# A change to a kernel

A Trainium2 kernel in Tile. Each change is traced through the code before it is run; then its result is given, and at the end why.

## The inputs

From the reference program:

~~~python
kernel_name = 'mk_conv_attn_hybrid_d2_conv_nhwc256_8cb289'
~~~

The reference program's inputs, by name, type and shape:

~~~text
x: float32 [8, 32, 32, 256]
L0_conv_conv_w: float32 [3, 3, 256, 192]
L0_conv_conv_b: float32 [192]
L0_conv_qkv_w: float32 [256, 192]
L0_conv_qkv_b: float32 [192]
L0_conv_attn_w: float32 [64, 64]
L0_conv_attn_b: float32 [64]
L0_conv_key_rel_w: float32 [63, 8]
L0_conv_key_rel_h: float32 [63, 8]
L1_attn_W_q: float32 [256, 128]
L1_attn_W_k: float32 [256, 128]
L1_attn_W_v: float32 [256, 128]
L1_attn_W_o: float32 [128, 256]
L1_attn_b_o: float32 [256]
L1_ffn_Wr: float32 [256, 8]
L1_ffn_br: float32 [8]
L1_ffn_W1: float32 [8, 256, 512]
L1_ffn_b1: float32 [8, 512]
L1_ffn_W2: float32 [8, 512, 256]
L1_ffn_b2: float32 [8, 256]
L1_ffn_gamma: float32 [256]
L1_ffn_beta: float32 [256]
~~~

## The kernel

This version passes the check below. Parts that the changes do not touch are left out, as marked.

~~~python
import math
from contextlib import ExitStack
import concourse.bass as bass
import concourse.tile as tile
from concourse import mybir
from concourse._compat import with_exitstack
from concourse.masks import make_identity
FP = mybir.dt.float32
I32 = mybir.dt.int32
AF = mybir.ActivationFunctionType
ALU = mybir.AluOpType
AX = mybir.AxisListType
PSUM = bass.MemoryType.PSUM
P = 128
B, HH, WW, C = 8, 32, 32, 256
S = HH * WW
NT = S // P
KC = C // P
NH, DH, DK = 8, 8, 64
HG = 4
NG = NH // HG
CO = C - DK
U = 128
E, F = 8, 512
NF = F // P
TOPK = 2
IB = 256
NIB = IB // P
GSIZE = 8
@with_exitstack
def kernel_body(
    ctx: ExitStack,
    tc: tile.TileContext,
# ... lines 34 to 56 left out
):
# ... lines 58 to 60 left out
    const = ctx.enter_context(tc.tile_pool(name="const", bufs=1))
    keep = ctx.enter_context(tc.tile_pool(name="keep", bufs=1))
    mv2 = keep.tile([P, B, NT, 2], FP, tag="mv2", name="mv2")
    meanT = keep.tile([P, KC, B], FP, tag="meanT", name="meanT")
    dram = ctx.enter_context(tc.tile_pool(name="dram", bufs=1, space=bass.MemoryType.DRAM))
    Td = [dram.tile([P, NT, C], FP, tag=f"Td{b}", name=f"Td{b}") for b in range(B)]
    ident = const.tile([P, P], FP, tag="ident", name="ident")
    make_identity(nc, ident)
    ones = const.tile([P, P], FP, tag="ones", name="ones")
    nc.gpsimd.memset(ones, 1.0)
    def layer_stats(st, mv, n, eps):
        for i in range(n):
            nc.vector.bn_aggr(mv[:, i, :], st[:, i : i + 1, :])
        rs = mv[:, 0:n, 1:2]
        nc.vector.tensor_scalar(rs, rs, eps, None, ALU.add)
        nc.scalar.activation(rs, rs, AF.Sqrt)
        nc.vector.reciprocal(rs, rs)
    with ExitStack() as ph:
        wp = ph.enter_context(tc.tile_pool(name="wp", bufs=1))
        work = ph.enter_context(tc.tile_pool(name="work", bufs=1))
        drw = ph.enter_context(tc.tile_pool(name="drw", bufs=1, space=bass.MemoryType.DRAM))
        ps_lg = ph.enter_context(tc.tile_pool(name="ps_lg", bufs=2, space=PSUM))
        ps_st = ph.enter_context(tc.tile_pool(name="ps_st", bufs=3, space=PSUM))
        ps_po = ph.enter_context(tc.tile_pool(name="ps_po", bufs=1, space=PSUM))
        def load_image(b):
            t = work.tile([P, NT, C], FP, tag="T", name="T", bufs=2)
            nc.sync.dma_start(out=t, in_=xt[b].rearrange("(t p) c -> p t c", p=P))
            return t
        T = {0: load_image(0)}
        def lg_tile(name):
            return ps_lg.tile([P, 2, 512], FP, tag="lg", name=name)
        def st_tile(name):
            return ps_st.tile([P, 512], FP, tag="st", name=name)
        qkvw = wp.tile([P, KC, 3 * DK], FP, tag="qkvw", name="qkvw")
        nc.scalar.dma_start(out=qkvw, in_=qkv_w.rearrange("(k p) o -> p k o", p=P))
        convw = wp.tile([P, 9 * KC, CO], FP, tag="convw", name="convw")
        nc.scalar.dma_start(out=convw, in_=conv_w.rearrange("a b (k p) o -> p (a b k) o", p=P))
        kqb = wp.tile([P, 1], FP, tag="kqb", name="kqb")
        nc.sync.dma_start(out=kqb, in_=qkv_b[0 : 2 * DK].rearrange("(p o) -> p o", o=1))
        kqs = wp.tile([P, 1], FP, tag="kqs", name="kqs")
        nc.gpsimd.memset(kqs[0:DK, :], 1.0)
        nc.gpsimd.memset(kqs[DK : 2 * DK, :], DH**-0.5)
        kqbs = wp.tile([P, 1], FP, tag="kqbs", name="kqbs")
        nc.vector.tensor_tensor(kqbs, kqb, kqs, ALU.mult)
        vb = wp.tile([P, DK], FP, tag="vb", name="vb")
        nc.sync.dma_start(out=vb, in_=qkv_b[2 * DK :].partition_broadcast(P))
        l0b = wp.tile([P, 1, C], FP, tag="l0b", name="l0b")
        nc.sync.dma_start(out=l0b[:, 0, 0:CO], in_=conv_b.partition_broadcast(P))
        nc.sync.dma_start(out=l0b[:, 0, CO:C], in_=attn_b.partition_broadcast(P))
        aw = wp.tile([DK, DK], FP, tag="aw", name="aw")
        nc.sync.dma_start(out=aw, in_=attn_w)
        wqkv1 = wp.tile([P, 3, KC, U], FP, tag="wqkv1", name="wqkv1")
        for i, w in enumerate((w_q, w_k, w_v)):
            nc.sync.dma_start(out=wqkv1[:, i], in_=w.rearrange("(k p) u -> p k u", p=P))
        wo = wp.tile([U, C], FP, tag="wo", name="wo")
        nc.sync.dma_start(out=wo, in_=w_o)
        bo = wp.tile([P, 1, C], FP, tag="bo", name="bo")
        nc.sync.dma_start(out=bo[:, 0, :], in_=b_o.partition_broadcast(P))
        gsel = wp.tile([P, P // GSIZE], FP, tag="gsel", name="gsel")
        nc.vector.tensor_reduce(gsel, ident.rearrange("p (g d) -> p g d", d=GSIZE), AX.X, ALU.add)
        gavg = wp.tile([P, P // GSIZE, GSIZE], FP, tag="gavg", name="gavg")
# ... lines 122 to 125 left out
        esel = wp.tile([P, 32], FP, tag="esel", name="esel")
        nc.vector.tensor_reduce(esel, ident.rearrange("p (c r) -> p r c", r=32), AX.X, ALU.add)
        hsel = wp.tile([P, HG], FP, tag="hsel", name="hsel")
        nc.vector.tensor_reduce(hsel, esel.rearrange("p (h d) -> p h d", d=DH), AX.X, ALU.add)
        rel = []
        for n, table in (("h", key_rel_h), ("w", key_rel_w)):
            M = table.shape[0]
            raw = wp.tile([M, DH], FP, tag=f"raw{n}", name=f"raw{n}")
            nc.sync.dma_start(out=raw, in_=table)
            rep = work.tile([P, 2048], FP, tag="pt", name=f"rep{n}", bufs=4)[0:M, 0:P].rearrange(
# ... lines 136 to 140 left out
            if n == "h":
                bd = work.tile([P, 2048], FP, tag="pt", name="bdh", bufs=4)[:, 0 : M * HG]
                bd = bd.rearrange("p (m h) -> p m h", h=HG)
            else:
                bd = wp.tile([P, M, HG], FP, tag="bdw", name="bdw")
# ... lines 146 to 150 left out
        NM = 48
        reld = wp.tile([P, NM, 16, HG], FP, tag="reld", name="reld")
# ... lines 153 to 157 left out
        KM = []
        oh = wp.tile([P, 16 + DH], FP, tag="oh", name="oh")
# ... lines 160 to 162 left out
        for i in range(NG):
            km = wp.tile([P, 2, 4, P], FP, tag=f"km{i}", name=f"km{i}")
# ... lines 165 to 173 left out
        for i in range(2):
            mc = wp.tile([P, 4, 68], FP, tag=f"mcol{i}", name=f"mcol{i}")
            nc.gpsimd.memset(mc, 0.0)
            mcols.append(mc)
        tab = wp.tile([P, 1], FP, tag="tab", name="tab")
        v32 = wp.tile([P, NT, NH, 32], FP, tag="v32", name="v32")
        nc.gpsimd.memset(v32, 0.0)
        nc.gpsimd.memset(v32[:, :, :, DH : DH + 1], 1.0)
        gpad = wp.tile([P, 3, KC, HH + 2, WW], FP, tag="gpad", name="gpad")
        nc.gpsimd.memset(gpad, 0.0)
        gflat = gpad.rearrange("p s k h w -> p s k (h w)")
        def pt_tile(name):
            return work.tile([P, 2048], FP, tag="pt", name=name, bufs=4)
        def f_tile(name):
            return work.tile([P, 2, 4, 512], FP, tag="F", name=name, bufs=3)
        def norm_steps(b, held):
            both = f_tile("x").rearrange("p a e s -> p a (e s)")
            xT = both[:, 0].rearrange("p (k s) -> p k s", k=KC)
            st = work.tile([P, KC, 2, 6], FP, tag="gst", name="gst", bufs=2)
            mv = work.tile([P, KC, 2], FP, tag="gmv", name="gmv", bufs=2)
            for kc in range(KC):
                for q in range(2):
                    tp = st_tile("tpx").rearrange("p (j t) -> p j t", j=4)
                    for j in range(4):
                        nc.tensor.transpose(tp[:, j, :], T[b][:, q * 4 + j, kc * P : (kc + 1) * P], ident)
                    dst = xT[:, kc, q * 512 : (q + 1) * 512]
                    nc.vector.tensor_copy(dst, tp.rearrange("p j t -> p (j t)"))
                    nc.vector.bn_stats(st[:, kc, q, :], dst)
                    yield
                nc.vector.bn_aggr(mv[:, kc, :], st[:, kc].rearrange("p q s -> p (q s)"))
            nc.gpsimd.tensor_tensor(T[b], T[b], l0b.to_broadcast([P, NT, C]), ALU.add)
            mean, var = mv[:, :, 0:1], mv[:, :, 1:2]
            pm = st_tile("pm")
            nc.tensor.matmul(pm[:, 0:KC], lhsT=gavg, rhs=mv[:, :, 0], start=True, stop=True)
            gm = work.tile([P, KC, 1], FP, tag="gm", name="gm", bufs=2)
            nc.vector.tensor_copy(gm[:, :, 0], pm[:, 0:KC])
            dm = work.tile([P, KC, 1], FP, tag="dm", name="dm", bufs=2)
            nc.vector.tensor_tensor(dm, mean, gm, ALU.subtract)
            nc.vector.tensor_tensor(dm, dm, dm, ALU.mult)
            nc.vector.tensor_tensor(dm, dm, var, ALU.add)
            yield
            pv = st_tile("pv")
            nc.tensor.matmul(pv[:, 0:KC], lhsT=gavg, rhs=dm[:, :, 0], start=True, stop=True)
            gr = work.tile([P, KC], FP, tag="gr", name="gr", bufs=2)
            nc.vector.tensor_scalar(gr, pv[:, 0:KC], 1e-5, None, ALU.add)
            nc.scalar.activation(gr, gr, AF.Sqrt)
            nc.vector.reciprocal(gr, gr)
            for kc in range(KC):
                xv = xT[:, kc, :].rearrange("p (h w) -> p h w", w=WW)
                nc.vector.tensor_scalar(
                    gpad[:, 1, kc, 1 : HH + 1, :], xv, gm[:, kc, :], gr[:, kc : kc + 1], ALU.subtract, ALU.mult
                )
            xn = both[:, 1].rearrange("p (k j t) -> p k j t", k=KC, j=NT)
            for kc in range(KC):
                for a in range(2):
                    for e in range(4):
                        nc.gpsimd.tensor_copy(
                            xn[:, kc, a * 4 + e].rearrange("p (y x) -> p x y", y=8),
                            gpad[:, 1, kc, 1 + 16 * a : 17 + 16 * a, 8 * e : 8 * e + 8],
                        )
            for kc in range(KC):
                mid = gpad[:, 1, kc, 1 : HH + 1]
                nc.gpsimd.tensor_copy(gpad[:, 0, kc, 1 : HH + 1, 1:WW], mid[:, :, 0 : WW - 1])
                nc.gpsimd.tensor_copy(gpad[:, 2, kc, 1 : HH + 1, 0 : WW - 1], mid[:, :, 1:WW])
            held["xn"] = xn
            yield
        def input_steps(b, held):
            kq = work.tile([P, S], FP, tag="kq", name="kq")
            for q in range(2):
                pk = st_tile("pk")
                for kc in range(KC):
                    nc.tensor.matmul(
                        pk,
                        lhsT=qkvw[:, kc, 0 : 2 * DK],
                        rhs=gflat[:, 1, kc, WW + 512 * q : WW + 512 * (q + 1)],
                        start=kc == 0,
                        stop=kc == KC - 1,
                    )
                    yield 0.86
                qs = slice(DK, 2 * DK)
                nc.scalar.activation(
                    kq[qs, q * 512 : (q + 1) * 512], pk[qs], AF.Identity, bias=kqbs[qs], scale=kqs[qs]
                )
                nc.vector.tensor_scalar(
                    kq[0:DK, q * 512 : (q + 1) * 512].rearrange("p (e y x) -> p x e y", e=4, y=8),
                    pk[0:DK].rearrange("p (x e y) -> p x e y", e=4, y=8),
                    kqb[0:DK],
                    None,
                    ALU.add,
                )
            for g in range(NG):
                for a in range(2):
                    for hl in range(HG):
# ... lines 267 to 271 left out
                        )
            pv = st_tile("pvv").rearrange("p (j c) -> p j c", c=DK)
            for j in range(NT):
                for kc in range(KC):
                    nc.tensor.matmul(
                        pv[:, j, :],
                        lhsT=held["xn"][:, kc, j, :],
                        rhs=qkvw[:, kc, 2 * DK : 3 * DK],
                        start=kc == 0,
                        stop=kc == KC - 1,
                    )
                yield 0.43
            nc.vector.tensor_tensor(
                v32[:, :, :, 0:DH],
                pv.rearrange("p j (h d) -> p j h d", d=DH),
                vb.rearrange("p (h d) -> p h d", d=DH).unsqueeze(1).to_broadcast([P, NT, NH, DH]),
                ALU.add,
            )
            kqv = kq.rearrange("p (x y) -> p x y", y=WW)
            rh = [work.tile([P, S], FP, tag="rh", name="rh", bufs=2) for _ in range(NG)]
            rw = f_tile("rw").rearrange("p a e s -> p (a e s)")
            rw = [rw[:, g * S : (g + 1) * S] for g in range(NG)]
            rwd = [drw.tile([P, S], FP, tag="rwd", name="rwd", bufs=2 * NG) for _ in range(NG)]
            rwq = work.tile([P, NT, NG, P], FP, tag="rwq", name="rwq")
            held.update(kq=kq, rh=rh, rwd=rwd, rwq=rwq)
            for which in range(2):
                for half in range(2):
                    prs = lg_tile("prel")
                    for i in range(16):
                        a = half * 16 + i
                        for g in range(NG):
                            rows = slice(DK + 32 * g, DK + 32 * g + 32)
                            dst = prs[:, g, i * 32 : (i + 1) * 32]
                            if which == 0:
                                lhsT = bdw[rows, (WW - 1 - a) * HG : (2 * WW - 1 - a) * HG]
                                nc.tensor.matmul(dst, lhsT=lhsT, rhs=kqv[rows, :, a], start=True, stop=True)
                            else:
                                for k in range(2):
                                    nc.tensor.matmul(
                                        dst[64 * k : 64 * k + 64],
                                        lhsT=reld[rows, HH - 1 - a + 16 * k, :],
                                        rhs=kqv[rows, a, :],
                                        start=True,
                                        stop=True,
                                    )
                        if i % 4 == 3 and i < 15:
                            yield 0.7
                    for g in range(NG):
                        if which == 0:
                            dst = rw[g].rearrange("p (x y) -> p y x", y=WW)[:, half * 16 : half * 16 + 16, :]
                            src = prs[:, g, :].rearrange("p (y x) -> p y x", x=HH)
                        else:
                            dst, src = rh[g][:, half * 512 : (half + 1) * 512], prs[:, g, :]
                        if g == 0:
                            nc.vector.tensor_copy(dst, src)
                        else:
                            nc.scalar.copy(dst, src)
                    if which == 0 and half == 1:
                        for g in range(NG):
                            nc.sync.dma_start(out=rwd[g], in_=rw[g])
                    yield 0.7
            for t2 in range(NT // 2):
                tp = st_tile("tpw").rearrange("p (t g c) -> p t g c", t=2, g=NG)
                for i in range(2):
                    t = t2 * 2 + i
                    for g in range(NG):
                        nc.tensor.transpose(tp[:, i, g, :], rw[g][:, t * P : (t + 1) * P], ident)
                if t2 % 2:
                    nc.vector.tensor_copy(rwq[:, t2 * 2 : t2 * 2 + 2], tp)
                else:
                    nc.scalar.copy(rwq[:, t2 * 2 : t2 * 2 + 2], tp)
                yield 0.43
        def conv_steps(b):
            n = 9 * KC
            for t in range(NT):
                pc = st_tile("pc")
                for i in range(n):
                    tap, kc = divmod(i, KC)
                    dy, dx = divmod(tap, 3)
                    nc.tensor.matmul(
                        pc[:, 0:CO],
                        lhsT=gflat[:, dx, kc, t * P + dy * WW : (t + 1) * P + dy * WW],
                        rhs=convw[:, i, :],
                        start=i == 0,
                        stop=i == n - 1,
                    )
                    if i == n - 1:
                        nc.vector.tensor_tensor(T[b][:, t, 0:CO], pc[:, 0:CO], T[b][:, t, 0:CO], ALU.add)
                    yield
        class Unit:
            def __init__(self, n, kq, rh, rwd):
                self.g, self.half = divmod(n, 2)
                g, cols = self.g, slice(self.half * 512, self.half * 512 + 512)
                self.rh = rh[g][:, cols]
                self.F = f_tile("F")
                for a in range(2):
                    for hl in range(HG):
                        r = 32 * ((hl + 2 * a) % HG)
                        h = g * HG + hl
                        nc.sync.dma_start(
                            out=self.F[r : r + 16, a],
                            in_=rh[g][a * 64 + hl : a * 64 + 64 : HG, cols].unsqueeze(1).to_broadcast([16, 4, 512]),
                        )
                        nc.sync.dma_start(
                            out=self.F[r + 16 : r + 24, a],
                            in_=kq[DK + h * DH : DK + (h + 1) * DH, cols].unsqueeze(1).to_broadcast([DH, 4, 512]),
                        )
                for a in range(2):
                    for hl in range(HG):
                        r = 32 * ((hl + 2 * a) % HG)
                        nc.sync.dma_start(
                            out=self.F[r + 24 : r + 32, a],
                            in_=rwd[g].rearrange("(e j h) s -> h j e s", e=4, h=HG)[hl, :, :, cols],
                        )
                self.mx = work.tile([P, 4, HG], FP, tag="mx", name="mx", bufs=2)
                self.pts = {}
                self.po = None
            def score(self, n, rwq):
                i, hl = divmod(n, HG)
                if hl == 0:
                    self.my = work.tile([P, WW, HG], FP, tag="my", name="my", bufs=2)
# ... lines 393 to 411 left out
            def fold(self, n):
                mc = mcols[n % 2]
                for c in (0, 64):
                    nc.vector.tensor_scalar(mc[:, :, c : c + HG], self.mx, -1.0, None, ALU.mult)
                pm = st_tile("pmx")
                for i in range(4):
                    nc.tensor.transpose(pm[0:68, i * P : (i + 1) * P], mc[:, i, :], ident)
                mb = work.tile([P, 512], FP, tag="mb", name="mb")
                nc.vector.tensor_tensor(mb[0:68], pm[0:68], self.rh[0:68], ALU.add)
                F = self.F
                for a, r, c in ((0, slice(0, P, 32), slice(0, 4)), (1, slice(64, P, 32), slice(64, 66)), (1, slice(0, 64, 32), slice(66, 68))):
                    k = c.stop - c.start
                    nc.sync.dma_start(out=F[r, a], in_=mb[c].unsqueeze(1).to_broadcast([k, 4, 512]))
            def weigh(self, j, heads, tile):
                a, e = divmod(j, 4)
                if j not in self.pts:
                    self.pts[j] = pt_tile("PT").rearrange("p (h s) -> p h s", h=HG)
                st = tile("st")
                for i, hl in enumerate(heads):
                    r = 32 * ((hl + 2 * a) % HG)
                    nc.tensor.matmul(
                        st[:, i, :] if len(heads) > 1 else st,
                        lhsT=KM[self.g][r : r + 32, a, e, :],
                        rhs=self.F[r : r + 32, a, e, :],
                        start=True,
                        stop=True,
                    )
                hs = heads[0] if len(heads) == 1 else slice(heads[0], heads[-1] + 1, heads[1] - heads[0])
                nc.scalar.activation(self.pts[j][:, hs, :], st, AF.Exp)
            def gather(self, j, parts):
                if self.po is None:
                    self.po = ps_po.tile([P, 512], FP, tag="po", name="po")
                cols = slice(parts[0] * P, parts[-1] * P + P)
                for hl in range(HG):
                    nc.tensor.matmul(
                        self.po[32 * hl : 32 * hl + 32, cols],
                        lhsT=v32[:, j, self.g * HG + hl, :],
                        rhs=self.pts[j][:, hl, cols],
                        start=j == 0,
                        stop=j == NT - 1 and parts[-1] == 3,
                    )
                if parts[-1] == 3:
                    pt = self.pts.pop(j)
                    if j == NT - 1:
                        self.close()
                        if self.g == NG - 1 and self.half:
                            nc.scalar.activation(tab, pt[:, 2, 0:1], AF.Sqrt)
            def close(self):
                self.os = work.tile([P, 512], FP, tag="os", name="os")
                nc.scalar.copy(self.os, self.po)
            def settle(self, at):
                pa = st_tile("pa")
                for i in range(4):
                    nc.tensor.transpose(pa[:, i * P : (i + 1) * P], self.os[:, i * P : (i + 1) * P], ident)
                pav = pa.rearrange("p (i h c) -> p i h c", i=4, h=HG)
                rc = work.tile([P, 4, HG, 1], FP, tag="rc", name="rc", bufs=2)
                nc.vector.reciprocal(rc, pav[:, :, :, DH : DH + 1])
                nc.vector.tensor_tensor(
                    at[:, self.half * 4 : self.half * 4 + 4, self.g * 32 : self.g * 32 + 32].rearrange(
                        "p i (h d) -> p i h d", d=DH
                    ),
                    pav[:, :, :, 0:DH],
                    rc.to_broadcast([P, 4, HG, DH]),
                    ALU.mult,
                )
        NU = 2 * NG
        LAG = 2
        def conv_layer_attention(b, kq, rh, rwd, rwq, ahead):
            at = work.tile([P, NT, DK], FP, tag="at", name="at")
            units = [Unit(n, kq, rh, rwd) for n in range(2)]
            conv = conv_steps(b)
            left = NT * 9 * KC - 2 * 9 * KC
            lead = NT + LAG
            for _ in range(2 * 9 * KC):
                next(conv)
            for s in range(NU * NT + lead + 2):
                u, j = divmod(s, NT)
                w, k = divmod(s - lead, NT)
                g, l = divmod(s - lead - 1, NT)
                if j == 0 and 0 < u < NU - 1:
                    units.append(Unit(u + 1, kq, rh, rwd))
                score, weigh, gather = u < NU, 0 <= w < NU, 0 <= g < NU
                if score:
                    units[u].score(2 * j, rwq)
                    if weigh:
                        units[w].weigh(k, (1,), st_tile)
                        units[w].weigh(k, (3,), st_tile)
                    if gather and l:
                        units[g].gather(l, (0, 1))
                    units[u].score(2 * j + 1, rwq)
                    if weigh:
                        units[w].weigh(k, (0,), st_tile)
                        units[w].weigh(k, (2,), st_tile)
                    if gather:
                        units[g].gather(l, (2, 3) if l else (0, 1, 2, 3))
                else:
                    if weigh:
                        units[w].weigh(k, (1, 3), lg_tile)
                        units[w].weigh(k, (0,), st_tile)
                        units[w].weigh(k, (2,), st_tile)
                    if gather:
                        units[g].gather(l, (0, 1, 2, 3))
                if 0 <= g and g <= NU and l == 0 and g > 0:
                    units[g - 1].settle(at)
                if not weigh and left:
                    todo = -(-left // (lead - s))
                    for _ in range(todo):
                        next(conv)
                    left -= todo
                if s % NT == 0 and 0 < u <= NU:
                    units[u - 1].fold(u - 1)
                if s > NU * NT:
                    next(ahead, None)
            for _ in ahead:
                pass
            aT = pt_tile("aT")[0:DK, 0:S]
            for q in range(2):
                tp = st_tile("tpa").rearrange("p (j t) -> p j t", j=4)
                for j in range(4):
                    nc.tensor.transpose(tp[0:DK, j, :], at[:, q * 4 + j, :], ident)
                nc.vector.tensor_copy(
                    aT[:, q * 512 : (q + 1) * 512], tp[0:DK].rearrange("p j t -> p (j t)")
                )
            pp = st_tile("pp").rearrange("p (t c) -> p t c", c=DK)
            for t in range(NT):
                nc.tensor.matmul(pp[:, t, :], lhsT=aT[:, t * P : (t + 1) * P], rhs=aw, start=True, stop=True)
            nc.vector.tensor_tensor(T[b][:, :, CO:C], pp, T[b][:, :, CO:C], ALU.add)
        def attention_layer(b, fill):
            st = work.tile([P, NT, 6], FP, tag="lst", name="lst")
            mv = work.tile([P, NT, 2], FP, tag="lmv", name="lmv")
            for t in range(NT):
                nc.vector.bn_stats(st[:, t, :], T[b][:, t, :])
            layer_stats(st, mv, NT, 1e-5)
            nc.scalar.activation(tab, mv[:, 0, 1:2], AF.Exp)
            fill(7.5)
            nT = pt_tile("nT").rearrange("p (k s) -> p k s", k=KC)
            for q in range(2):
                tps = [st_tile("tpn").rearrange("p (j t) -> p j t", j=4) for _ in range(KC)]
                for j in range(4):
                    t = q * 4 + j
                    n = work.tile([P, C], FP, tag="n", name="n", bufs=2)
                    nc.vector.tensor_scalar(
                        n, T[b][:, t, :], mv[:, t, 0:1], mv[:, t, 1:2], ALU.subtract, ALU.mult
                    )
                    for kc in range(KC):
                        nc.tensor.transpose(tps[kc][:, j, :], n[:, kc * P : (kc + 1) * P], ident)
                    nc.gpsimd.tensor_tensor(T[b][:, t, :], T[b][:, t, :], n, ALU.add)
                    fill(0.7)
                for kc in range(KC):
                    nc.scalar.copy(nT[:, kc, q * 512 : (q + 1) * 512], tps[kc].rearrange("p j t -> p (j t)"))
            nc.gpsimd.tensor_tensor(T[b], T[b], bo.to_broadcast([P, NT, C]), ALU.add)
            fill(5.6)
            qkv = f_tile("qkv").rearrange("p a e s -> p (a e s)")
            qk = [qkv[:, i * S : (i + 1) * S] for i in range(2)]
            v1 = qkv[:, 2 * S : 3 * S].rearrange("p (t u) -> p t u", u=U)
            for i in range(2):
                for q in range(2):
                    pq = st_tile("pq")
                    for kc in range(KC):
                        nc.tensor.matmul(
# ... lines 572 to 596 left out
            rs = work.tile([P, NT, 1], FP, tag="rs", name="rs")
            rc = work.tile([P, NT, 1], FP, tag="rc1", name="rc1")
            pts = {}
            st2 = work.tile([P, NT, 6], FP, tag="lst", name="lst2")
            def scores(i):
# ... lines 602 to 611 left out
                nm = work.tile([P, 1], FP, tag="nm", name="nm", bufs=4)
                nc.vector.tensor_reduce(nm, lg, AX.X, ALU.max, negate=True)
                nc.vector.tensor_scalar(nm, nm, scale, None, ALU.mult)
                nc.scalar.activation(prs[:, i % 4, :], lg, AF.Exp, bias=nm, scale=scale, accum_out=rs[:, i, :])
            def turn(i):
                if i % NIB == 0:
                    pts[i // NIB] = pt_tile("pt").rearrange("p (j q) -> p j q", j=NT)
                for c in range(2):
# ... lines 620 to 624 left out
                    if c == 0:
                        nc.vector.tensor_copy(dst, tp)
                    else:
                        nc.scalar.copy(dst, tp)
            def gather(ib):
                po = ps_po.tile([P, 512], FP, tag="po", name="po1")
                pt = pts.pop(ib)
                for jc in range(NT):
                    nc.tensor.matmul(
                        po[:, 0:IB], lhsT=v1[:, jc, :], rhs=pt[:, jc, :], start=jc == 0, stop=jc == NT - 1
                    )
                os = work.tile([P, 512], FP, tag="os", name="os1")[:, 0:IB]
                nc.scalar.copy(os, po[:, 0:IB])
                two = slice(ib * NIB, ib * NIB + NIB)
                nc.vector.reciprocal(rc[:, two], rs[:, two])
                return os
            def project(ib, os):
                pa = st_tile("pa1").rearrange("p (i c) -> p i c", c=C)
                for i in range(NIB):
                    nc.tensor.matmul(pa[:, i, :], lhsT=os[:, i * P : (i + 1) * P], rhs=wo, start=True, stop=True)
                for i in range(NIB):
                    t = ib * NIB + i
                    tt = T[b][:, t, :]
                    nc.vector.scalar_tensor_tensor(tt, pa[:, i, :], rc[:, t, :], tt, ALU.mult, ALU.add)
                    nc.vector.bn_stats(st2[:, t, :], tt)
                    nc.vector.bn_aggr(mv2[:, b, t, :], st2[:, t : t + 1, :])
# ... lines 651 to 664 left out
            for ib in range(max(0, (NT - 2) // NIB), NT // NIB):
                os = gather(ib)
                fill(0.8)
                project(ib, os)
            m = mv2[:, b]
            rs2 = m[:, :, 1:2]
            nc.vector.tensor_scalar(rs2, rs2, 1e-5, None, ALU.add)
            nc.scalar.activation(rs2, rs2, AF.Sqrt)
            nc.vector.reciprocal(rs2, rs2)
            mr = work.tile([P, NT], FP, tag="mr", name="mr")
            nc.vector.tensor_tensor(mr, m[:, :, 0], m[:, :, 1], ALU.mult)
            fill(2.0)
            pmt = st_tile("pmt")
            for kc in range(KC):
                for t in range(NT):
                    nc.tensor.matmul(
                        pmt[:, kc : kc + 1],
                        lhsT=T[b][:, t, kc * P : (kc + 1) * P],
                        rhs=m[:, t, 1:2],
                        start=t == 0,
                        stop=t == NT - 1,
                    )
            nc.tensor.matmul(pmt[:, KC : KC + NT], lhsT=ones, rhs=mr, start=True, stop=True)
            mrs = work.tile([P, 1], FP, tag="mrs", name="mrs")
            nc.vector.tensor_reduce(mrs, pmt[:, KC : KC + NT], AX.X, ALU.add)
            nc.vector.tensor_scalar(meanT[:, :, b], pmt[:, 0:KC], mrs, 1.0 / S, ALU.subtract, ALU.mult)
            nc.sync.dma_start(out=Td[b], in_=T[b])
        with tc.manual_schedule(engines={mybir.EngineType.PE}):
            held = {}
            for _ in norm_steps(0, held):
                pass
            for _ in input_steps(0, held):
                pass
            for b in range(B):
                T[b + 1] = load_image(b + 1) if b + 1 < B else None
                nxt = {}
                conv_layer_attention(
                    b,
                    *(held[k] for k in ("kq", "rh", "rwd", "rwq")),
                    norm_steps(b + 1, nxt) if b + 1 < B else iter(()),
                )
                steps = input_steps(b + 1, nxt) if b + 1 < B else iter(())
                def fill(us):
                    while us > 0:
                        took = next(steps, None)
                        if took is None:
                            break
                        us -= took
                attention_layer(b, fill)
                fill(1000.0)
                held = nxt
                del T[b]
    small = ctx.enter_context(tc.tile_pool(name="small", bufs=1))
    fw = ctx.enter_context(tc.tile_pool(name="fw", bufs=2))
    work = ctx.enter_context(tc.tile_pool(name="fwork", bufs=2))
    ps_t = ctx.enter_context(tc.tile_pool(name="ps_t", bufs=2, space=PSUM))
    ps_h = ctx.enter_context(tc.tile_pool(name="ps_h", bufs=3, space=PSUM))
    ps_y = ctx.enter_context(tc.tile_pool(name="ps_y", bufs=3, space=PSUM))
    wr = small.tile([P, KC, E], FP, tag="wr", name="wr")
    nc.sync.dma_start(out=wr, in_=w_r.rearrange("(k p) e -> p k e", p=P))
    br = small.tile([B, E], FP, tag="br", name="br")
    nc.sync.dma_start(out=br, in_=b_r.partition_broadcast(B))
    b1sb = small.tile([E, F], FP, tag="b1sb", name="b1sb")
    nc.sync.dma_start(out=b1sb, in_=b1)
    b2sb = small.tile([E, C], FP, tag="b2sb", name="b2sb")
    nc.sync.dma_start(out=b2sb, in_=b2)
    gam = small.tile([P, C], FP, tag="gam", name="gam")
    nc.sync.dma_start(out=gam, in_=gamma.partition_broadcast(P))
    bet = small.tile([P, 1, C], FP, tag="bet", name="bet")
    nc.sync.dma_start(out=bet[:, 0, :], in_=beta.partition_broadcast(P))
    iota_i = small.tile([B, E], I32, tag="iota_i", name="iota_i")
    nc.gpsimd.iota(iota_i, pattern=[[1, E]], base=0, channel_multiplier=0)
    iota = small.tile([B, E], FP, tag="iota", name="iota")
    nc.vector.tensor_copy(iota, iota_i)
    def sm(shape, name):
        return small.tile(shape, FP, tag=name, name=name)
    plog = ps_t.tile([P, 512], FP, tag="t", name="plog")
    for kc in range(KC):
        nc.tensor.matmul(plog[0:B, 0:E], lhsT=meanT[:, kc, :], rhs=wr[:, kc, :], start=kc == 0, stop=kc == KC - 1)
    logits = sm([B, E], "logits")
    nc.vector.tensor_tensor(logits, plog[0:B, 0:E], br, ALU.add)
    def softmax(dst, src, name):
        n = src.shape[1]
        m, d, s = sm([B, 1], f"{name}_m"), sm([B, n], f"{name}_d"), sm([B, 1], f"{name}_s")
        nc.vector.tensor_reduce(m, src, AX.X, ALU.max)
        nc.vector.tensor_scalar(d, src, m, None, ALU.subtract)
        nc.scalar.activation(dst, d, AF.Exp, accum_out=s)
        nc.vector.reciprocal(s, s)
        nc.vector.tensor_scalar(dst, dst, s, None, ALU.mult)
        return d
    rw = sm([B, E], "rw")
    softmax(rw, logits, "sm1")
    pload = ps_t.tile([P, 512], FP, tag="t", name="pload")
# ... lines 758 to 792 left out
    prow = ps_t.tile([P, 512], FP, tag="t", name="prow")
    pw = ps_t.tile([P, 512], FP, tag="t", name="pw")
# ... lines 795 to 803 left out
    idx_i = small.tile([1, TOPK * B], I32, tag="idx_i", name="idx_i")
# ... lines 805 to 810 left out
    ptr = ps_t.tile([P, 512], FP, tag="t", name="ptr")
# ... lines 812 to 817 left out
    pb = ps_t.tile([P, NF, TOPK * B], FP, tag="t", name="pb")
# ... lines 819 to 824 left out
    def load_image(b):
        t = work.tile([P, NT, C], FP, tag="T2", name="T2")
        nc.sync.dma_start(out=t, in_=Td[b])
        return t
    def load_experts(b):
        ws = []
        for k in range(TOPK):
            n = k * B + b
            e = nc.sync.value_load(idx_i[0:1, n : n + 1], min_val=0, max_val=E - 1)
            w1t = fw.tile([P, KC, F], FP, tag=f"w1_{k}", name=f"w1_{k}")
# ... lines 835 to 837 left out
            w2t = fw.tile([P, NF, C], FP, tag=f"w2_{k}", name=f"w2_{k}")
# ... lines 839 to 844 left out
    nxt = load_experts(0)
    tn = load_image(0)
    for b in range(B):
# ... lines 848 to 851 left out
        n2 = work.tile([P, NT, C], FP, tag="n2", name="n2")
        n2T = work.tile([P, KC, S], FP, tag="n2T", name="n2T")
# ... lines 854 to 857 left out
        for kc in range(KC):
            for q in range(2):
                tp = ps_t.tile([P, 4, P], FP, tag="t", name="tp2")
# ... lines 861 to 869 left out
        for q in range(2):
            hT = work.tile([P, TOPK * NF, 512], FP, tag="hT", name="hT")
            for k in range(TOPK):
                for f in range(NF):
                    phd = ps_h.tile([P, 512], FP, tag="h", name="phd")
# ... lines 875 to 885 left out
            r = work.tile([P, 4, C], FP, tag="r", name="r")
            st = work.tile([P, 4, 6], FP, tag="fst", name="fst")
            mv = work.tile([P, 4, 2], FP, tag="fmv", name="fmv")
            for j in range(4):
                py = ps_y.tile([P, C], FP, tag="y", name="py")
# ... lines 891 to 903 left out
            y = work.tile([P, 4, C], FP, tag="yo", name="yo")
# ... lines 905 to 912 left out
_INS = [
# ... lines 914 to 936 left out
_OUTS = [((8, 32, 32, 256), "float32")]
def kernel(**inputs):
# ... lines 939 to 945 left out
    for name in _INS:
        a = _np.ascontiguousarray(inputs[name])
        arrays[f"in_{name}_dram"] = a
        args.append(nc.dram_tensor(f"in_{name}_dram", a.shape, _mybir.dt.from_np(a.dtype), kind="ExternalInput").ap())
    for i, (shape, dtype) in enumerate(_OUTS):
        dt = _mybir.dt.from_np(_np.dtype(dtype))
        args.append(nc.dram_tensor(f"out_{i}_dram", shape, dt, kind="ExternalOutput").ap())
# ... lines 953 to 957 left out
~~~

## The check

Each version is built for the chip and then run in the instruction-level simulator with its race detector on. The run must end, and the outputs must be finite and agree with the reference within bounds. A version can fail by a data race, a semaphore race, a deadlock, NaN or inf, wrong values, a read of memory that it has not written, or a refusal by the build. The simulator fills memory that was never written with NaN and refuses most reads of bytes that still belong to an earlier tile. Tile gives a tile its slot at its first write; tiles of one tag take their slots in the order in which the code first writes them, while other ready work may be reordered; a deadlock over slots is found when the kernel is built.

## Change 1, to the kernel above

~~~diff
--- before.py
+++ after.py
@@ -89,6 +89,8 @@
         T = {0: load_image(0)}
         def lg_tile(name):
             return ps_lg.tile([P, 2, 512], FP, tag="lg", name=name)
+        def po_tile(name):
+            return ps_po.tile([P, 512], FP, tag="po", name=name)
         def st_tile(name):
             return ps_st.tile([P, 512], FP, tag="st", name=name)
         qkvw = wp.tile([P, KC, 3 * DK], FP, tag="qkvw", name="qkvw")
@@ -186,9 +188,8 @@
             return work.tile([P, 2048], FP, tag="pt", name=name, bufs=4)
         def f_tile(name):
             return work.tile([P, 2, 4, 512], FP, tag="F", name=name, bufs=3)
-        def norm_steps(b, held):
-            both = f_tile("x").rearrange("p a e s -> p a (e s)")
-            xT = both[:, 0].rearrange("p (k s) -> p k s", k=KC)
+        def norm_steps(b):
+            xT = pt_tile("xT").rearrange("p (k s) -> p k s", k=KC)
             st = work.tile([P, KC, 2, 6], FP, tag="gst", name="gst", bufs=2)
             mv = work.tile([P, KC, 2], FP, tag="gmv", name="gmv", bufs=2)
             for kc in range(KC):
@@ -199,7 +200,7 @@
                     dst = xT[:, kc, q * 512 : (q + 1) * 512]
                     nc.vector.tensor_copy(dst, tp.rearrange("p j t -> p (j t)"))
                     nc.vector.bn_stats(st[:, kc, q, :], dst)
-                    yield
+                    yield True
                 nc.vector.bn_aggr(mv[:, kc, :], st[:, kc].rearrange("p q s -> p (q s)"))
             nc.gpsimd.tensor_tensor(T[b], T[b], l0b.to_broadcast([P, NT, C]), ALU.add)
             mean, var = mv[:, :, 0:1], mv[:, :, 1:2]
@@ -211,19 +212,26 @@
             nc.vector.tensor_tensor(dm, mean, gm, ALU.subtract)
             nc.vector.tensor_tensor(dm, dm, dm, ALU.mult)
             nc.vector.tensor_tensor(dm, dm, var, ALU.add)
-            yield
+            yield True
             pv = st_tile("pv")
             nc.tensor.matmul(pv[:, 0:KC], lhsT=gavg, rhs=dm[:, :, 0], start=True, stop=True)
             gr = work.tile([P, KC], FP, tag="gr", name="gr", bufs=2)
             nc.vector.tensor_scalar(gr, pv[:, 0:KC], 1e-5, None, ALU.add)
             nc.scalar.activation(gr, gr, AF.Sqrt)
             nc.vector.reciprocal(gr, gr)
+            yield None
             for kc in range(KC):
                 xv = xT[:, kc, :].rearrange("p (h w) -> p h w", w=WW)
                 nc.vector.tensor_scalar(
                     gpad[:, 1, kc, 1 : HH + 1, :], xv, gm[:, kc, :], gr[:, kc : kc + 1], ALU.subtract, ALU.mult
                 )
-            xn = both[:, 1].rearrange("p (k j t) -> p k j t", k=KC, j=NT)
+            for kc in range(KC):
+                mid = gpad[:, 1, kc, 1 : HH + 1]
+                nc.gpsimd.tensor_copy(gpad[:, 0, kc, 1 : HH + 1, 1:WW], mid[:, :, 0 : WW - 1])
+                nc.gpsimd.tensor_copy(gpad[:, 2, kc, 1 : HH + 1, 0 : WW - 1], mid[:, :, 1:WW])
+        def by_tiles():
+            xn = f_tile("x").rearrange("p a e s -> p (a e s)")[:, 0 : KC * S]
+            xn = xn.rearrange("p (k j t) -> p k j t", k=KC, j=NT)
             for kc in range(KC):
                 for a in range(2):
                     for e in range(4):
@@ -231,12 +239,7 @@
                             xn[:, kc, a * 4 + e].rearrange("p (y x) -> p x y", y=8),
                             gpad[:, 1, kc, 1 + 16 * a : 17 + 16 * a, 8 * e : 8 * e + 8],
                         )
-            for kc in range(KC):
-                mid = gpad[:, 1, kc, 1 : HH + 1]
-                nc.gpsimd.tensor_copy(gpad[:, 0, kc, 1 : HH + 1, 1:WW], mid[:, :, 0 : WW - 1])
-                nc.gpsimd.tensor_copy(gpad[:, 2, kc, 1 : HH + 1, 0 : WW - 1], mid[:, :, 1:WW])
-            held["xn"] = xn
-            yield
+            return xn
         def input_steps(b, held):
             kq = work.tile([P, S], FP, tag="kq", name="kq")
             for q in range(2):
@@ -249,7 +252,7 @@
                         start=kc == 0,
                         stop=kc == KC - 1,
                     )
-                    yield 0.86
+                    yield 0.86, False
                 qs = slice(DK, 2 * DK)
                 nc.scalar.activation(
                     kq[qs, q * 512 : (q + 1) * 512], pk[qs], AF.Identity, bias=kqbs[qs], scale=kqs[qs]
@@ -280,7 +283,7 @@
                         start=kc == 0,
                         stop=kc == KC - 1,
                     )
-                yield 0.43
+                yield 0.43, False
             nc.vector.tensor_tensor(
                 v32[:, :, :, 0:DH],
                 pv.rearrange("p j (h d) -> p j h d", d=DH),
@@ -315,7 +318,7 @@
                                         stop=True,
                                     )
                         if i % 4 == 3 and i < 15:
-                            yield 0.7
+                            yield 0.7, True
                     for g in range(NG):
                         if which == 0:
                             dst = rw[g].rearrange("p (x y) -> p y x", y=WW)[:, half * 16 : half * 16 + 16, :]
@@ -329,7 +332,7 @@
                     if which == 0 and half == 1:
                         for g in range(NG):
                             nc.sync.dma_start(out=rwd[g], in_=rw[g])
-                    yield 0.7
+                    yield 0.7, True
             for t2 in range(NT // 2):
                 tp = st_tile("tpw").rearrange("p (t g c) -> p t g c", t=2, g=NG)
                 for i in range(2):
@@ -340,11 +343,11 @@
                     nc.vector.tensor_copy(rwq[:, t2 * 2 : t2 * 2 + 2], tp)
                 else:
                     nc.scalar.copy(rwq[:, t2 * 2 : t2 * 2 + 2], tp)
-                yield 0.43
-        def conv_steps(b):
+                yield 0.43, False
+        def conv_steps(b, place):
             n = 9 * KC
             for t in range(NT):
-                pc = st_tile("pc")
+                pc = place[0]("pc")
                 for i in range(n):
                     tap, kc = divmod(i, KC)
                     dy, dx = divmod(tap, 3)
@@ -440,7 +443,7 @@
                 nc.scalar.activation(self.pts[j][:, hs, :], st, AF.Exp)
             def gather(self, j, parts):
                 if self.po is None:
-                    self.po = ps_po.tile([P, 512], FP, tag="po", name="po")
+                    self.po = po_tile("po")
                 cols = slice(parts[0] * P, parts[-1] * P + P)
                 for hl in range(HG):
                     nc.tensor.matmul(
@@ -476,14 +479,15 @@
                 )
         NU = 2 * NG
         LAG = 2
-        def conv_layer_attention(b, kq, rh, rwd, rwq, ahead):
+        def conv_layer_attention(b, kq, rh, rwd, rwq, conv, between):
             at = work.tile([P, NT, DK], FP, tag="at", name="at")
             units = [Unit(n, kq, rh, rwd) for n in range(2)]
-            conv = conv_steps(b)
-            left = NT * 9 * KC - 2 * 9 * KC
+            left = conv.left
             lead = NT + LAG
-            for _ in range(2 * 9 * KC):
-                next(conv)
+            go = True
+            first = min(left, 30)
+            conv.run(first)
+            left -= first
             for s in range(NU * NT + lead + 2):
                 u, j = divmod(s, NT)
                 w, k = divmod(s - lead, NT)
@@ -506,24 +510,24 @@
                         units[g].gather(l, (2, 3) if l else (0, 1, 2, 3))
                 else:
                     if weigh:
-                        units[w].weigh(k, (1, 3), lg_tile)
                         units[w].weigh(k, (0,), st_tile)
                         units[w].weigh(k, (2,), st_tile)
+                        units[w].weigh(k, (1, 3), lg_tile)
                     if gather:
                         units[g].gather(l, (0, 1, 2, 3))
                 if 0 <= g and g <= NU and l == 0 and g > 0:
                     units[g - 1].settle(at)
-                if not weigh and left:
+                if not weigh:
                     todo = -(-left // (lead - s))
-                    for _ in range(todo):
-                        next(conv)
+                    conv.run(todo)
                     left -= todo
+                    if s > 1 and go:
+                        go = next(between, None)
+                elif s == lead:
+                    for _ in between:
+                        pass
                 if s % NT == 0 and 0 < u <= NU:
                     units[u - 1].fold(u - 1)
-                if s > NU * NT:
-                    next(ahead, None)
-            for _ in ahead:
-                pass
             aT = pt_tile("aT")[0:DK, 0:S]
             for q in range(2):
                 tp = st_tile("tpa").rearrange("p (j t) -> p j t", j=4)
@@ -627,7 +631,7 @@
                     else:
                         nc.scalar.copy(dst, tp)
             def gather(ib):
-                po = ps_po.tile([P, 512], FP, tag="po", name="po1")
+                po = po_tile("po1")
                 pt = pts.pop(ib)
                 for jc in range(NT):
                     nc.tensor.matmul(
@@ -673,47 +677,70 @@
             nc.vector.reciprocal(rs2, rs2)
             mr = work.tile([P, NT], FP, tag="mr", name="mr")
             nc.vector.tensor_tensor(mr, m[:, :, 0], m[:, :, 1], ALU.mult)
-            fill(2.0)
+            acc = work.tile([P, C], FP, tag="acc", name="acc")
+            eng = nc.gpsimd if b + 1 < B else nc.vector
+            eng.tensor_scalar(acc, T[b][:, 0, :], m[:, 0, 1:2], None, ALU.mult)
+            for t in range(1, NT):
+                eng.scalar_tensor_tensor(acc, T[b][:, t, :], m[:, t, 1:2], acc, ALU.mult, ALU.add)
+            nc.sync.dma_start(out=Td[b], in_=T[b])
+            return acc, mr
+        def token_mean(b, acc, mr):
             pmt = st_tile("pmt")
             for kc in range(KC):
-                for t in range(NT):
-                    nc.tensor.matmul(
-                        pmt[:, kc : kc + 1],
-                        lhsT=T[b][:, t, kc * P : (kc + 1) * P],
-                        rhs=m[:, t, 1:2],
-                        start=t == 0,
-                        stop=t == NT - 1,
-                    )
+                nc.tensor.matmul(
+                    pmt[:, kc : kc + 1], lhsT=acc[:, kc * P : (kc + 1) * P], rhs=ones[:, 0:1], start=True, stop=True
+                )
             nc.tensor.matmul(pmt[:, KC : KC + NT], lhsT=ones, rhs=mr, start=True, stop=True)
             mrs = work.tile([P, 1], FP, tag="mrs", name="mrs")
             nc.vector.tensor_reduce(mrs, pmt[:, KC : KC + NT], AX.X, ALU.add)
             nc.vector.tensor_scalar(meanT[:, :, b], pmt[:, 0:KC], mrs, 1.0 / S, ALU.subtract, ALU.mult)
-            nc.sync.dma_start(out=Td[b], in_=T[b])
+        class Conv:
+            def __init__(self, b):
+                self.place = [po_tile]
+                self.steps = conv_steps(b, self.place)
+                self.left = NT * 9 * KC if b < B else 0
+            def run(self, n):
+                n = min(n, self.left)
+                for _ in range(n):
+                    next(self.steps)
+                self.left -= n
         with tc.manual_schedule(engines={mybir.EngineType.PE}):
             held = {}
-            for _ in norm_steps(0, held):
+            for _ in norm_steps(0):
                 pass
+            held["xn"] = by_tiles()
             for _ in input_steps(0, held):
                 pass
+            conv = Conv(0)
+            means = []
             for b in range(B):
-                T[b + 1] = load_image(b + 1) if b + 1 < B else None
-                nxt = {}
-                conv_layer_attention(
-                    b,
-                    *(held[k] for k in ("kq", "rh", "rwd", "rwq")),
-                    norm_steps(b + 1, nxt) if b + 1 < B else iter(()),
-                )
-                steps = input_steps(b + 1, nxt) if b + 1 < B else iter(())
+                last = b + 1 == B
+                if not last:
+                    T[b + 1] = load_image(b + 1)
+                def between():
+                    if means:
+                        token_mean(*means.pop())
+                        yield True
+                    if not last:
+                        yield from norm_steps(b + 1)
+                conv.place[0] = st_tile
+                conv_layer_attention(b, *(held[k] for k in ("kq", "rh", "rwd", "rwq")), conv, between())
+                held, conv = {}, Conv(b + 1)
+                if not last:
+                    held["xn"] = by_tiles()
+                steps = iter(()) if last else input_steps(b + 1, held)
                 def fill(us):
                     while us > 0:
-                        took = next(steps, None)
+                        took, small = next(steps, (None, None))
                         if took is None:
                             break
                         us -= took
-                attention_layer(b, fill)
+                        if small:
+                            conv.run(4)
+                means.append((b, *attention_layer(b, fill)))
                 fill(1000.0)
-                held = nxt
                 del T[b]
+            token_mean(*means.pop())
     small = ctx.enter_context(tc.tile_pool(name="small", bufs=1))
     fw = ctx.enter_context(tc.tile_pool(name="fw", bufs=2))
     work = ctx.enter_context(tc.tile_pool(name="fwork", bufs=2))
~~~

### Trace

1. The hunks in the diff's order.
 - `po_tile` names the `ps_po` tile: tag `po`, one slot, one bank.
 - `norm_steps` puts xT in tag `pt`, adds `yield None` before the gpad writes, and drops xn.
 - `by_tiles` writes xn into an `F` tile.
 - `input_steps` yields pairs with a flag.
 - `conv_steps` takes its tile from `place[0]`.
 - `Unit.gather` and the later `gather` call `po_tile`.
 - `conv_layer_attention` receives a `Conv` object and `between`; the weigh order in the tail changes.
 - `attention_layer` builds `acc` (1 KiB per partition) and returns it with `mr`; `token_mean` does the matmuls.
 - The main loop starts conv of b+1 inside `fill`, four steps per flagged yield.

2. PSUM space. `ps_lg` holds 2 tiles of [2, 512] fp32, or 4 banks; `ps_st` holds 3 and `ps_po` holds 1. The sum is 8 banks of 2 KiB, unchanged and full. Tag `po` really has a single slot.

3. gpad. Can norm of b+1 overwrite gpad while conv of b still needs it?
 - `todo = -(-left // (lead - s))` has lead = 10, so at s = 9 the divisor is 1 and everything left runs.
 - For b = 0, left is 144, first is 30, and 114 remain: 12 at s = 0, then about 11 or 12 each, and 0 after s = 9.
 - In norm, 4 transpose yields and the dm yield are `True`, then comes `yield None`; starting at s = 2 this takes six calls without `token_mean`, seven with it, so s = 7 or 8. `go` is then None and the calls stop.
 - At s = 10, w = 0 makes `weigh` true and `elif s == lead` drains the generator, which writes gpad after every conv matmul in program order. Tile tracks the WAR. Closed.

4. xT in `pt`, four slots. It is live from s = 2 to s = 10. At s = 10 one PT tile is opened before the drain, so two are live, and nothing on xT's path needs a PT tile to be released. No cycle appears here.

5. xn in `F`, three slots. `by_tiles` comes after all four units. Its tile follows four F tiles, whose last readers, the weigh matmuls, were all issued earlier. `rw` and `qkv` follow in code order, as the old order had them after x. The xn values read gpad slot 1 after the drain wrote it. This also closes.

6. Conv started early: which tile does it use? `Conv.__init__` sets `self.place = [po_tile]`, and `conv.place[0] = st_tile` runs only just before `conv_layer_attention`. For b = 0 the object `Conv(0)` does no step before that line, so its tiles come from `st`. After it, `held, conv = {}, Conv(b + 1)` makes Conv(1), and `fill` calls `conv.run(4)` on it with place still `po_tile`.
 One pc tile needs n = 9 * KC = 18 steps. Its only reader, the `tensor_tensor` into `T[b][:, t, 0:CO]`, is issued at i = 17.

7. Question: is a pc tile still open in the only `po` slot when `po1` is needed? Count the yields of `input_steps(1)`.
 - Unflagged first: 2 x 2 of 0.86 = 3.44, then 8 of 0.43 = 3.44, total 6.88.
 - Flagged: for each of 2 x 2 (which, half), yields at i = 3, 7, 11 and one at the end, so 16 of 0.7.
 - Then 4 unflagged of 0.43.
 The left-out lines of `input_steps` lie inside the loop over hl, which closes with a call's parenthesis; the counted yields are printed.

8. Run `fill` in `attention_layer(0)`.
 - `fill(7.5)`: 6.88 leaves 0.62, one flagged yield follows. Conv is at 4 steps, tile t = 0 open in `po`.
 - The loop over q and j calls `fill(0.7)` eight times; 0.7 - 0.7 is 0, so each takes one yield. Flagged total 9, conv at 36 = 2 x 18. Tiles t = 0 and 1 are complete, the slot can be released.
 - `fill(5.6)`: the 7 remaining flagged yields take 4.9, about 0.7 remains, and 0.43 yields cover it. Flagged total 16, conv at 64 = 3 x 18 + 10.
 So t = 0, 1, 2 are done and t = 3 has its first 10 matmuls in `po`, with 8 matmuls and the add not yet issued.

9. Can anything finish t = 3 before the gather? Conv.run is called from `fill` only on a flagged yield, and all 16 are spent. Later fills, including any in left-out lines, can obtain only the unflagged 0.43 yields. The next call is `conv.run(first)` with first = min(80, 30) in `conv_layer_attention(1)`, after `attention_layer(0)` and `fill(1000.0)`.

10. The printed tail of `attention_layer` runs `for ib in range(max(0, (NT - 2) // NIB), NT // NIB)`, that is ib = 3, and calls `gather(3)`: `po = po_tile("po1")`, then a matmul with `start=jc == 0`. This first write needs the `po` slot. The slot belongs to pc of t = 3 until its last accessor, the add at i = 17. That add needs conv steps 65 to 72.
 Those steps stand later on TensorE, and `tc.manual_schedule(engines={mybir.EngineType.PE})` covers this region, so PE is taken in written order. Thus the po1 matmul waits for the release, the release waits for conv matmuls, and the conv matmuls stand behind the po1 matmul on the same queue. The cycle is complete. An earlier gather in a left-out line could only meet the same open tile sooner.

11. Could a different fill path avoid it? The count of 64 does not depend on timing; these are Python counters while the code is traced. The `min(n, self.left)` clip does not act, since 64 < 144.

12. Remaining places.
 - `token_mean` for b: acc sums T times rstd over t, then the matmul with `ones[:, 0:1]` sums over partitions, equal to the old sum. `acc` and `mr` are one-slot tiles read at s = 2 of the next image, before their next write.
 - `eng.scalar_tensor_tensor` on GpSimd touches only SBUF, so the PSUM ban in the Trainium skill's "PSUM — Partial Sum Buffer" page does not apply; the skill does not say whether this op with a pointer scalar is accepted there. The printed lines show no refusal.
 - `fill`'s `next(steps, (None, None))` unpacks for an exhausted iterator.
 - The tail's weigh order uses the same `st` and `lg` slots.

13. Weighing. The slot cycle on `po` occurs for b = 0 on every schedule that keeps PE order, and the build looks for such cycles. Values and races are never reached. The forecast is a deadlock over the `po` slot, between the open conv tile t = 3 of image 1 and `po1` of image 0. The one rival is a build refusal of the GpSimd op, which no line supports.

Verdict before the run: it deadlocks (chance of passing: 4 in 100).

### Result

The version was refused by the build.

~~~text
ValueError: I-2640: Engine Pool is invalid for TensorScalarPtr instruction. Must be DVE. A scalar_tensor_tensor runs only on the Vector engine (DVE), and the compiler refuses the program. Use nc.vector.scalar_tensor_tensor
  line 981, in kernel: kernel_body(tc, *args)
  line 740, in kernel_body: means.append((b, *attention_layer(b, fill)))
  line 684, in attention_layer: eng.scalar_tensor_tensor(acc, T[b][:, t, :], m[:, t, 1:2], acc, ALU.mult, ALU.add)
~~~

## Trying a fix

The message refuses `scalar_tensor_tensor` on Pool, at its line 684. For image 0, `b + 1 < B` makes `eng` `nc.gpsimd`, so the first pass of the loop over t stops the build; step 12 left this open. The change's `eng = nc.gpsimd if b + 1 < B else nc.vector` set it off. This `scalar_tensor_tensor` needs the Vector engine, which image 7 already selects for both calls. No other printed `scalar_tensor_tensor` runs on GpSimd.

The refusal comes before slots are scheduled, so the fault of steps 8 to 10 remains: 64 steps leave the fourth tile open in the only `po` slot. The repair here also stops `fill` at a tile's end. Capping at 54 steps closes three tiles and leaves 90 steps for `st`, without a second `po` slot in full PSUM.

~~~diff
--- before.py
+++ after.py
@@ -679,5 +679,5 @@
             nc.vector.tensor_tensor(mr, m[:, :, 0], m[:, :, 1], ALU.mult)
             acc = work.tile([P, C], FP, tag="acc", name="acc")
-            eng = nc.gpsimd if b + 1 < B else nc.vector
+            eng = nc.vector
             eng.tensor_scalar(acc, T[b][:, 0, :], m[:, 0, 1:2], None, ALU.mult)
             for t in range(1, NT):
@@ -737,5 +737,5 @@
                         us -= took
                         if small:
-                            conv.run(4)
+                            conv.run(min(4, conv.left - (NT - 3) * 9 * KC))
                 means.append((b, *attention_layer(b, fill)))
                 fill(1000.0)
~~~

Both calls that build `acc` now run on the Vector engine. `fill` runs 13 times 4 steps, then 2, then 0; step 54 includes the third tile's add, so `po1` finds its slot releasable. The other 90 steps end by s = 9, before gpad is rewritten. PSUM is unchanged. The remaining risks are the SBUF total with the new `acc`, another slot cycle in left-out lines, and the changed summation order in the token mean; all look modest. Chance of passing: 84 in 100.

The patched version was refused by the build.

~~~text
ValueError: Not enough space for pool "work" with 127.1875 kb per partition, max_allocated=0 in MemoryType.SB. There was 127.15625 kb per partition left
  Pool allocated at kernel.py:80
  line 981, in kernel: kernel_body(tc, *args)
~~~

### A second try, on top of the first

The run shows that the Pool refusal is gone, and that a space fault it hid now shows; slot scheduling is not yet judged. Pool `work` asks for 127.1875 kb per partition and 127.15625 kb is left, so it is 0.03125 kb, or 32 bytes, too large. The change's new `acc`, [P, C] in fp32, takes 1 KiB there; xT and xn moved within existing tags and add none.

A repair must free at least 32 bytes. Tag `gst` holds KC * 2 * 6 * 4 = 96 bytes per slot in two slots. `norm_steps` takes one such tile per image, and its last reader, `bn_aggr`, is traced before the next image's tile is written. One slot therefore suffices, while `acc` keeps its own tile across the image boundary as the change intends.

~~~diff
--- before.py
+++ after.py
@@ -191,5 +191,5 @@
         def norm_steps(b):
             xT = pt_tile("xT").rearrange("p (k s) -> p k s", k=KC)
-            st = work.tile([P, KC, 2, 6], FP, tag="gst", name="gst", bufs=2)
+            st = work.tile([P, KC, 2, 6], FP, tag="gst", name="gst", bufs=1)
             mv = work.tile([P, KC, 2], FP, tag="gmv", name="gmv", bufs=2)
             for kc in range(KC):
~~~

The pool falls by 96 bytes to 127.09375 kb, below the 127.15625 kb left. The `gst` tile is written and read only by Vector instructions of one `norm_steps`, whose generator is drained before the next begins, so one slot adds no cycle. The capped conv steps still close the `po` tile before `po1`. What remains is a cycle or a value fault that only scheduling or the simulator can show; the printed order gives none. Chance of passing: 83 in 100.

The patched version passed the check.

The run confirms that the patched version builds and computes right; it was not run on a chip. The patch cures the refusal and the space shortage. The cap on `conv.run` was not tested alone, so the `po` cycle stays unproven by a run. Given up are the GpSimd placement of `acc` for images 0 to 6, 10 of the 64 early conv steps, and the second `gst` slot.

## Why change 1 failed

Two rules of the build decide. `scalar_tensor_tensor` is accepted on the Vector engine only, as the first message states, and a pool must fit in the SBUF bytes that remain when it is placed, as the second shows. Before the change the token sum was a set of matmuls over `T[b]` into `pmt`: it had no such op and no `acc` tile, so neither rule was touched.

On a chip. The build refuses this version, so no program exists and nothing reaches a chip.

The trace in hindsight. Step 12 went wrong on this op: it settled for "The printed lines show no refusal", and step 13 set the refusal aside as a rival "which no line supports". The `scalar_tensor_tensor` in `project` is on `nc.vector`, but it reads `pa` in PSUM, which GpSimd cannot access, so it neither supports nor refutes the op on GpSimd. No printed line showed the op accepted there, so an op new to its engine was left unproven. The refusal is raised while `attention_layer(0)` is traced, before any slot cycle is looked for, so the ranking was wrong too.

Step 1 noted the 1 KiB of `acc`, but step 2 added up PSUM alone, and no step weighed that tile against the SBUF that was left. The exact shortage was not counted from the printed lines; it should have been named as an open risk.

Steps 7 to 10 recount correctly: 16 flagged yields, 64 conv steps, 3 x 18 + 10. The cycle is likely real, but no build reached it: both refusals came first, and the patched version already holds the cap.

To carry over. When a change puts an op on an engine where the kernel has not used it before, check that this exact op is accepted there before weighing scheduling faults: `scalar_tensor_tensor` is refused on Pool. When it adds an SBUF tile, hold the pool's new total against the space left, because a pool can miss by a few bytes.
